# A change to a kernel

A Trainium2 kernel in raw Bass. Each change is traced through the code before it is run; then its result is given, and at the end why.

## The inputs

From the reference program:

~~~python
kernel_name = 'mk_prb_d1_jaxref_r4_d640e3'
~~~

The reference program's inputs, by name, type and shape:

~~~text
L0_attn_hidden_states: float32 [16, 512, 256]
L0_attn_up_w: float32 [512, 256]
L0_attn_gate_w: float32 [512, 256]
L0_attn_conv_w: float32 [512, 4]
L0_attn_conv_b: float32 [512]
L0_attn_q_w: float32 [64, 512]
L0_attn_k_w: float32 [64, 512]
L0_attn_g_w: float32 [64, 512]
L0_attn_g_b: float32 [64]
L0_attn_tau_w: float32 [64, 512]
L0_attn_tau_b: float32 [64]
L0_attn_ig_w1: float32 [16, 512]
L0_attn_ig_w2: float32 [512, 16]
L0_attn_ig_b2: float32 [512]
L0_attn_residual_weight: float32 [512]
L0_attn_norm_weight: float32 [512]
L0_attn_down_w: float32 [256, 512]
L0_ffn_w1_w: float32 [1024, 256]
L0_ffn_w1_s: float32 [1024]
L0_ffn_w2_w: float32 [1024, 256]
L0_ffn_w2_s: float32 [1024]
L0_ffn_h1_w: float32 [1024, 1024]
L0_ffn_h1_s: float32 [1024]
L0_ffn_h2_w: float32 [1024, 1024]
L0_ffn_h2_s: float32 [1024]
L0_ffn_w3_w: float32 [256, 1024]
L0_ffn_w3_s: float32 [256]
~~~

## The kernel

This version passes the check below. Parts that the changes do not touch are left out, as marked.

~~~python
# ... lines 1 to 3 stand in the diff
from concourse import mybir
F32 = mybir.dt.float32
F32R = mybir.dt.float32r
ALU = mybir.AluOpType
ACT = mybir.ActivationFunctionType
P = 128
B, T, H = 16, 512, 256
DI, K, R, W = 512, 64, 16, 4
F = 1024
CH = 128
NC = 2
N = CH * NC
HALVES = T // N
HB, DB, FB = H // P, DI // P, F // P
LEVELS = 7
UP = CH // 2
MOVING = 3 * CH // 2
STEP = (32, 8, 2)
# ... lines 22 to 37 stand in the diff
    e = (np.cos(np.pi * (np.arange(400) + 0.5) / 400) + 1) / 2
    c = np.polynomial.Chebyshev.fit(e, np.log1p(e) / e, LOG_DEG, domain=[0, 1])
    return [float(x) for x in c.convert(kind=np.polynomial.Polynomial).coef]
class Signal:
    def __init__(self, sem, per_half, primed=0):
        self.sem, self.n, self.primed = sem, per_half, primed
    def at(self, half, k=None):
        seq, place = half
        k = self.n if k is None else k
        return seq * (HALVES * self.n) + (place * self.n + k + self.primed)
class SeqSignal:
    def __init__(self, sem, per_seq):
        self.sem, self.n = sem, per_seq
    def at(self, seq, k=None):
        return seq * self.n + (self.n if k is None else k)
def layer_program(nc, x, stage_w, ig1t, ig2t, convw, convb, projb, resw, normw, s1, s2, sh1, sh2, s3, ident,
                  masks, out):
    ctx = ExitStack()
    with ctx:
        def sb(name, shape, dt=F32):
            return ctx.enter_context(nc.sbuf_tensor(name, shape, dt))
        def sig(name, per_half, primed=0):
# ... lines 60 to 62 left out
        def sem(name):
            return ctx.enter_context(nc.semaphore(name))
        def at_same_place(name, shape, dt, place):
            return nc.alloc_sbuf_tensor_at(name, shape, dt, offset=place)
# ... lines 67 to 72 left out
        wwhole_place = next_place()
        wwhole = sb("wwhole", [P, len(WHOLE), STAGE], F32R)
        whi = sb("whi", [P, len(SPLIT), STAGE], F32R)
        wlo = sb("wlo", [P, len(SPLIT), STAGE], F32R)
        combs = sb("combs", [P, HB, 2, R], F32R)
        ig1w = sb("ig1w", [P, DB, R])
        ig2s = sb("ig2s", [ZK, DI], F32R)
        convw_s = sb("convw_s", [P, DB, W])
        convb_s = sb("convb_s", [P, DB])
        projb_s = sb("projb_s", [P, 1])
        projb_half = sb("projb_half", [P, 1])
        resw_s = sb("resw_s", [P, DB])
        normw_s = sb("normw_s", [P, DB])
        s1_s, s2_s = sb("s1_s", [P, FB]), sb("s2_s", [P, FB])
        sh1_s, sh2_s = sb("sh1_s", [P, FB]), sb("sh2_s", [P, FB])
        s3_s = sb("s3_s", [P, H])
        ident_s = sb("ident_s", [P, P])
        pair_mask = sb("pair_mask", [P, UP])
        in_block = [sb(f"in_block{m}", [P, CH // m]) for m in (2, 8, 32)]
        sub_block = [sb(f"sub_block{m}", [P, 4]) for m in (2, 8)]
# ... lines 93 to 98 stand in the diff
        xin = sb("xin", [P, HALVES, NC, H])
        lie_off(7)
        xnth, xntl = sb("xnth", [P, HB, N], F32R), sb("xntl", [P, HB, N], F32R)
# ... lines 102 to 110 stand in the diff
        raw = sb("raw", [P, 2, 2, N])
        xbuf = sb("xbuf", [P, DB, W - 1 + N])
        shift = sb("shift", [P, DB, N])
        lie_off(7)
        parth, partl = sb("parth", [P, DB, N], F32R), sb("partl", [P, DB, N], F32R)
        sgate = sb("sgate", [P, DB, N])
        zs = sb("zs", [ZK, N], F32R)
        v = sb("v", [P, NC, DI])
        small = sb("small", [P, UP + 8 * CH])
        work = sb("work", [P, DB * N + NC * H + N])
        tanhv = work[:, 0:NC * DI].rearrange("p (c d) -> p c d", c=NC)
        lev_k = [work[:, i * CH:(i + 1) * CH] for i in range(3)]
        lev_q = [work[:, 3 * CH + 2 * MOVING + UP:4 * CH + 2 * MOVING + UP],
                 work[:, 3 * CH:3 * CH + MOVING], work[:, 3 * CH + MOVING:3 * CH + 2 * MOVING]]
        lev_1 = work[:, 3 * CH + 2 * MOVING:3 * CH + 2 * MOVING + UP]
        near = work[:, CH:3 * CH + 2 * MOVING + UP]
# ... lines 127 to 132 stand in the diff
        kdq = sb("kdq", [P, N], F32R)
        kd, qhl = kdq[:].rearrange("p (c a k) -> p c a k", c=NC, a=2), kdq[:]
        state_low, state = mixed[0:K, 0:DI], mixed[0:K, DI:2 * DI]
        stats = sb("stats", [P, NC, 6])
# ... lines 137 to 142 stand in the diff
        fb = [ctx.enter_context(nc.psum_tensor(f"fb{i}", [P, 512], F32)) for i in range(4)]
        abx = ctx.enter_context(nc.psum_tensor("ab", [P, 4, 512], F32))
# ... lines 145 to 155 stand in the diff
        up_mm, z_mm, l1_mm, gate_mm = sig("up_mm", 2), sig("z_mm", 1), sig("l1_mm", FB), sig("gate_mm", 2)
        xt_mm, ig_mm, pr_mm, dg_mm = sig("xt_mm", NC), sig("ig_mm", NC), sig("pr_mm", 1), sig("dg_mm", 1)
# ... lines 158 to 160 left out
        rs_mm, ln_mm, w3_mm = sig("rs_mm", 1), sig("ln_mm", 1, 1), sig("w3_mm", 1, 1)
# ... lines 162 to 184 left out
        msq_d, fin_d, stat_d, var_d, xn_d, ln_lo = (sig("msq_d", 1, 1), sig("fin_d", 5, 5), sig("stat_d", 3, 3),
# ... lines 186 to 189 left out
        q_s, k_s, bsum, t1, t2, t3, t4, t5 = (small[:, UP + i * CH:UP + (i + 1) * CH] for i in range(8))
        pair_q, kg = small[:, 0:UP + CH], t4
# ... lines 192 to 204 stand in the diff
        def later(ap, m, r):
            return ap.rearrange("p (s t) -> p s t", t=4 * m)[:, :, (r + 1) * m:]
        def streamed(ap, m, r):
            first, n = (0, 3, 5)[r] * CH // 4, (3 - r) * CH // 4
            return ap[..., first:first + n].rearrange("p (s t) -> p s t" if len(ap.shape) == 2 else "p c (s t) -> p c s t", t=(3 - r) * m)
        def rounds(engine):
            return nc.Fori(0, B - 1, engines=[engine.engine], hint_back_edge=True)
        block = ctx.enter_context(nc.Block())
# ... lines 213 to 230 stand in the diff
                if i < 2:
                    sp.wait_ge(w3_mm.sem, w3_mm.at((seq, p - 1)))
                else:
                    used, m_used = LOADS[i - 2]
                    mm = {"w1": l1_mm, "h1": h1_mm, "h2": h2_mm}[used]
                    sp.wait_ge(mm.sem, mm.at(me, m_used + 1))
                if name == "w3":
                    src, dst = stage_w[CHUNKS.index(f"w3{m}")], stream[:, i % 2, :]
                else:
                    first, n = CHUNKS.index(name + "0"), 4 if name == "w1" else FB
                    src = stage_w[first:first + n, :, m * P:(m + 1) * P].rearrange("k p o -> p k o")
                    dst = stream[:, i % 2, 0:n * P].rearrange("p (k o) -> p k o", k=n)
                sp.dma_start(dst, src).then_inc(stream_in[i % 2], 16)
            def half(seq, p, last, exact):
                me = (seq, p)
                if not (last and p == HALVES - 1):
                    if p == 0:
                        sp.wait_ge(x_out[1], seq * 16 + 16)
                        sp.dma_start(xin[:, 1, :, :], x[seq * HALVES + 1]).then_inc(x_in[1], 16)
                    else:
# ... lines 251 to 258 stand in the diff
                with rounds(sp) as seq:
                    for p in range(HALVES):
                        half(seq, p, False, exact)
                for p in range(HALVES):
                    half(B - 1, p, True, exact)
            sp.wait_ge(flag_dve, 2)
            inexact_weights = sp.value_load(general[0:1, 0:1])
# ... lines 266 to 271 stand in the diff
        @block.gpsimd
        def _(pool):
            pool.memset(minus_half[:], -0.5).then_inc(prep_pool, 1)
            pool.memset(ones[:], 1.0).then_inc(prep_pool, 1)
            pool.memset(xbuf[:], 0.0).then_inc(prep_pool, 1)
            pool.memset(later_k[:], 1.0).then_inc(prep_pool, 1)
            pool.wait_ge(prep_pool, 1)
            def normalise(me):
                pool.wait_ge(var_d.sem, var_d.at(me))
                pool.tensor_tensor(rstd[:], varp[:], minus_half[:], ALU.pow).then_inc(rstd_d.sem, 1)
            def half(seq, p, last):
                me = (seq, p)
                pool.wait_ge(qk_ev.sem, qk_ev.at(me, 2 * NC))
                pool.tensor_tensor(k_sq[:], k_s, k_s, ALU.mult).then_inc(ksq_d.sem, 1)
                pool.wait_ge(ss_d.sem, ss_d.at(me))
                pool.tensor_tensor(rkn[:], ssk[:], minus_half[:], ALU.pow).then_inc(rkn_d.sem, 1)
                if not (last and p == HALVES - 1):
                    normalise(me)
                pool.wait_ge(msq_d.sem, msq_d.at(me))
                pool.tensor_tensor(rms[:], msq[:], minus_half[:], ALU.pow).then_inc(rms_d.sem, 1)
# ... lines 292 to 298 left out
        def _(pe):
# ... lines 300 to 308 left out
            def ffn_weight(exact, name, k, m):
# ... lines 310 to 316 left out
                return stream[:, LOADS.index((name, m)) % 2, k * P:(k + 1) * P]
            def loaded(exact, me, name, m):
                if not exact:
# ... lines 320 to 342 stand in the diff
                    pe.wait_ge(kd_lo.sem, kd_lo.at(me[0]))
                for h in range(HB):
# ... lines 345 to 357 stand in the diff
                    pe.matmul(ab[2][0:R, 0:N], combs[:, k, 0, :], xl[:, k, :], start=False, stop=False)
                pe.matmul(ab[2][0:Z, 0:N], both[1], xh[:, 1, :], start=False, stop=True).then_inc(z_mm.sem, 1)
                for b in range(2):
                    pe.wait_ge(o_d.sem, o_d.at(prev, b + 1))
                    for m in (2 * b, 2 * b + 1):
                        pairs = []
                        for k in range(HB):
                            pairs += three(*split_w("up", k, m * P, (m + 1) * P, DI), xh[:, k, :], xl[:, k, :])
                        mm = wide(ab[b][:, (m % 2) * N:(m % 2 + 1) * N], pairs)
                    mm.then_inc(up_mm.sem, 1)
                def layer1(m):
# ... lines 369 to 372 left out
                    elif m >= 4:
                        pe.wait_ge(l1_d.sem, l1_d.at(me, m - 3))
                    loaded(exact, me, "w1", m)
# ... lines 376 to 381 stand in the diff
                    mm.then_inc(l1_mm.sem, 1)
                def gate(b):
                    if b == 0:
                        pe.wait_ge(z_lo.sem, z_lo.at(me))
                    else:
                        pe.wait_ge(fin_d.sem, fin_d.at(prev))
                    for m in (2 * b, 2 * b + 1):
                        pairs = []
                        for k in range(HB):
# ... lines 391 to 398 stand in the diff
                    if c == 1:
# ... lines 400 to 405 stand in the diff
                        input_gate(0)
                    layer1(m)
                for c in range(NC):
                    pe.wait_ge(x_ev.sem, x_ev.at(me))
                    for d in range(DB):
                        mm = pe.transpose(ab[c][:, d * P:(d + 1) * P], xbuf[:, d, W - 1 + c * CH:W - 1 + (c + 1) * CH], ident_s[:])
                    mm.then_inc(xt_mm.sem, 1)
                input_gate(1)
# ... lines 414 to 419 stand in the diff
                        lo = j * DI + k * P
# ... lines 421 to 426 stand in the diff
                    for k in range(FB):
# ... lines 428 to 430 left out
                        for m in range(outs):
                            wb = ffn_weight(exact, name, k, m)
                            mm = wide(fb[m // 2][:, (m % 2) * N:(m % 2 + 1) * N], [(wb, a) for a in parts(exact, ih[:, k, :], il[:, k, :])],
# ... lines 434 to 537 left out
                for c in range(NC):
# ... lines 539 to 543 left out
                    mm = wide(ab[3][:, c * H:(c + 1) * H], pairs)
                mm.then_inc(dn_mm.sem, 1)
                pe.wait_ge(sqsum_d.sem, sqsum_d.at(me))
                pe.wait_ge(gelu2_d.sem, gelu2_d.at(me, 4))
                for c in range(NC):
                    mm = pe.matmul(fb[1][:, c:c + 1], sqsum[:, c * CH:(c + 1) * CH], ones[:, 0:1], start=True, stop=True)
                mm.then_inc(rs_mm.sem, 1)
# ... lines 551 to 559 stand in the diff
            pe.wait_ge(flag_dve, 2)
            inexact_weights = pe.value_load(general[0:1, 0:1])
# ... lines 562 to 566 left out
        def _(act):
            def ln_high(me):
                act.wait_ge(ln_mm.sem, ln_mm.at(me))
# ... lines 570 to 596 stand in the diff
                        act.wait_ge(halo_d.sem, halo_d.at(prev))
                    act.activation(xbuf[:, 2 * b:2 * b + 2, W - 1:], ab[b][:].rearrange("p (d t) -> p d t", d=2), ACT.Copy).then_inc(x_ev.sem, 1)
                    act.wait_ge(x_ev.sem, x_ev.at(me, b + 1))
                    for d in (2 * b, 2 * b + 1):
                        act.activation(shift[:, d, :], xbuf[:, d, 0:N], ACT.Identity, bias=convb_s[:, d:d + 1],
                                       scale=convw_s[:, d, 0:1]).then_inc(tap0.sem, 1)
                act.wait_ge(z_mm.sem, z_mm.at(me))
                for part in (0, 2):
                    act.activation(zs[Z * part:Z * (part + 1), :], ab[2][0:Z, 0:N], ACT.Copy).then_inc(z_ev.sem, 1)
                def high(src, dst, b, done):
                    act.activation(dst[:, 2 * b:2 * b + 2, :], src, ACT.Copy).then_inc(done.sem, 1)
# ... lines 608 to 613 stand in the diff
                    if m >= 4:
                        act.wait_ge(l1_d.sem, l1_d.at(me, m - 3))
                    act.activation(silu1[:, m % 4, :], fb[m % 4][:, 0:N], ACT.Silu, scale=s1_s[:, m:m + 1]).then_inc(silu_d.sem, 1)
# ... lines 617 to 619 left out
                def gate(b):
                    act.wait_ge(gate_mm.sem, gate_mm.at(me, b + 1))
                    act.activation(sgate[:, 2 * b:2 * b + 2, :], ab[2 + b][:].rearrange("p (d t) -> p d t", d=2), ACT.Silu).then_inc(gate_ev.sem, 1)
# ... lines 623 to 646 stand in the diff
                                   scale=0.5).then_inc(qk_ev.sem, 1)
                act.preload_act_table_set("natural_log_exp_and_others")
# ... lines 649 to 651 left out
                for c in range(NC):
                    act.activation(k_s[rows(c), :], ab[2][K:P, c * CH:(c + 1) * CH], ACT.Copy).then_inc(qk_ev.sem, 1)
# ... lines 654 to 698 left out
                for b in range(4):
# ... lines 700 to 704 left out
                    if b == 0:
                        act.wait_ge(att_d.sem, att_d.at(me))
                        act.activation(att[:, 1, :], att[:, 1, :], ACT.Copy, scale=rkn[:, 1:2]).then_inc(att_sc.sem, 1)
                        act.activation(atth[:, 0, :], att[:, 0, :], ACT.Copy, scale=rkn[:, 0:1]).then_inc(att_hi.sem, 1)
                    if b == 2 and p == 0:
                        act.wait_ge(su_mm.sem, su_mm.at(seq))
                        act.activation(state_low, ab[3][rows(1), :], ACT.Copy).then_inc(st_copy.sem, 1)
                if not (last and p == HALVES - 1):
                    ln_high(me)
                act.activation(sq[:], sgate[:], ACT.Square).then_inc(sq_d.sem, 1)
                if p == 0:
# ... lines 716 to 727 stand in the diff
            for s in (o_d, fin_d, msq_d, halo_d, w3_mm):
                dve.sem_inc(s.sem, s.primed)
            def low(dst, src, hi):
                return dve.tensor_tensor(dst, src, hi.bitcast(F32), ALU.subtract)
            def statistics(me):
                seq, p = me
                if p == -1:
                    nxt = 0
                    dve.wait_ge(x_in[0], 16)
                else:
                    nxt = 1 - p
                    dve.wait_ge(x_in[nxt], seq * 16 + (16 if p == 0 else 32))
                for c in range(NC):
                    dve.bn_stats(stats[:, c, :], xin[:, nxt, c, :]).then_inc(stat_d.sem, 1)
            def variances(me):
                for c in range(NC):
                    ag = dve.bn_aggr(mv[:, c, :], stats[:, c, :])
                ag.then_inc(stat_d.sem, 1)
                dve.wait_ge(stat_d.sem, stat_d.at(me, 3))
                dve.tensor_scalar(varp[:], mv[:, :, 1], EPS, None, ALU.add).then_inc(var_d.sem, 1)
            def normalise(me):
                seq, p = me
                nxt = 0 if p == -1 else 1 - p
                dve.wait_ge(rstd_d.sem, rstd_d.at(me))
                for c in range(NC):
                    ts = dve.tensor_scalar(xn[:, c, :], xin[:, nxt, c, :], mv[:, c, 0:1], rstd[:, c:c + 1], ALU.subtract, ALU.mult)
                ts.then_inc(xn_d.sem, 1)
# ... lines 755 to 812 stand in the diff
                    dve.wait_ge(silu_d.sem, silu_d.at(me, m + 1))
                    dve.scalar_tensor_tensor(raw[:, (m // 2) % 2, m % 2, :], fb[m % 4][:, N:2 * N], s2_s[:, m:m + 1],
                                             silu1[:, m % 4, :], ALU.mult, ALU.mult).then_inc(l1_d.sem, 1)
                def hid0(b):
                    dve.wait_ge(hid0_hi.sem, hid0_hi.at(me, b + 1))
                    low(hid0l[:, 2 * b:2 * b + 2, :], raw[:, b % 2, :, :], hid0h[:, 2 * b:2 * b + 2, :]).then_inc(hid0_lo.sem, 1)
                def conv(j):
                    for d in range(DB):
                        if j == 1:
                            dve.wait_ge(tap0.sem, tap0.at(me, d + 1))
                        else:
                            dve.wait_ge(conv_d.sem, conv_d.at(me, (j - 2) * DB + d + 1))
                        dve.scalar_tensor_tensor(shift[:, d, :], xbuf[:, d, j:j + N], convw_s[:, d, j:j + 1], shift[:, d, :],
                                                 ALU.mult, ALU.add).then_inc(conv_d.sem, 1)
                conv(1)
# ... lines 828 to 848 stand in the diff
                    ins.then_inc(gs.sem, 1)
# ... lines 850 to 1043 left out
                if p == 0:
                    dve.wait_ge(st_hi.sem, st_hi.at(seq))
                    low(statel[rows(0), :], state, stateh[rows(0), :])
                    low(statel[rows(1), :], state, stateh[rows(0), :]).then_inc(st_lo.sem, 1)
                dve.wait_ge(rs_mm.sem, rs_mm.at(me))
                dve.tensor_scalar(msq[:], fb[1][:, 0:NC], 1.0 / DI, EPS, ALU.mult, ALU.add).then_inc(msq_d.sem, 1)
                dve.wait_ge(fin_d.sem, fin_d.at(me, 3))
                dve.wait_ge(rms_d.sem, rms_d.at(me))
# ... lines 1052 to 1062 stand in the diff
    from concourse import mybir as _mybir
    from concourse.bass_utils import run_bass_kernel_spmd as _run
    a = {n.removeprefix("L0_"): _np.asarray(v) for n, v in inputs.items()}
    def blocks(w):
# ... lines 1067 to 1070 left out
    up, w3 = a["attn_up_w"], blocks(a["ffn_w3_w"])
# ... lines 1072 to 1080 left out
    masks = _np.zeros((P, LEVELS, UP), _np.float32)
# ... lines 1082 to 1103 left out
    for name, v in arrays.items():
        arrays[name] = v = _np.ascontiguousarray(v)
        args.append(nc.dram_tensor(name, v.shape, _mybir.dt.from_np(v.dtype), kind="ExternalInput").ap())
# ... lines 1107 to 1111 left out
~~~

## The check

Each version is built for the chip and then run in the instruction-level simulator with its race detector on. The run must end, and the outputs must be finite and agree with the reference within bounds. A version can fail by a data race, a semaphore race, a deadlock, NaN or inf, wrong values, a read of memory that it has not written, or a refusal by the build. The simulator fills memory that was never written with NaN and refuses most reads of bytes that still belong to an earlier tile.

## Change 1, to the kernel above

~~~diff
--- before.py
+++ after.py
@@ -1,3 +1,4 @@
+import itertools
 from contextlib import ExitStack
 import concourse.bass as bass
 import numpy as np
@@ -22,16 +23,20 @@
 EPS = 1e-5
 KEPS2 = 1e-24
 STAGE = 1024
-SLOTS = 8
 LOG_DEG = 10
-CHUNKS = (["up"] + [f"w1{k}" for k in range(2)] + [f"w2{k}" for k in range(2)] + ["gate", "proj"]
-          + [f"h1{k}" for k in range(5)] + ["comb"] + [f"h1{k}" for k in range(5, 8)] + ["down"]
-          + [f"h2{k}" for k in range(8)] + ["w30", "w31"])
+CHUNKS = (["up", "comb", "gate"] + [f"{w}{k}" for w in ("w1", "w2") for k in range(2)] + ["proj"]
+          + [f"h1{k}" for k in range(8)] + ["down"] + [f"h2{k}" for k in range(8)] + ["w30", "w31"])
+ROUNDED = ("up", "comb", "gate", "proj", "down")
 Z = 2 * R
 ZB = 3 * Z
 ZK = ZB + 2
-COMB = CHUNKS.index("comb")
 SPLIT = {"up": 0, "gate": 1, "proj": 2, "down": 3}
+ACT_FLAGS = {"first": ("w20", "w21"), 0: ("h10",), 1: ("h12",), 2: ("h13",), 3: ("h15",), 4: ("h16",), 5: ("h17",)}
+ACT_LAST = ("down", "h20", "h22", "h24", "h26", "w31")
+DVE_FLAGS = {0: ("w10",), 2: ("w11",), 3: ("h11",), 6: ("h14",)}
+DVE_LAST = ("tables", "h21", "down", "h23", "h25", "h27", "w30")
+ACT_FLAGGED, DVE_FLAGGED = (sum(len(names) for names in flags.values()) + len(ends) - 1
+                            for flags, ends in ((ACT_FLAGS, ACT_LAST), (DVE_FLAGS, DVE_LAST[1:])))
 LOADS = [(n, m) for n in ("w1", "h1", "h2") for m in range(FB)] + [("w3", 0), ("w3", 1)]
 WHOLE = {n: i for i, n in enumerate(c for c in CHUNKS if c not in SPLIT and c != "comb")}
 def log1p_ratio():
@@ -93,6 +98,7 @@
         ones = sb("ones", [P, CH])
         minus_half = sb("minus_half", [P, NC])
         stream = at_same_place("stream", [P, 2, STAGE], F32, wwhole_place)
+        wplain = at_same_place("wplain", [P, len(WHOLE), STAGE], F32, wwhole_place)
         inexact = sb("inexact", [P, len(WHOLE)])
         inexact_sum = sb("inexact_sum", [P, 1])
         general = sb("general", [1, 1], mybir.dt.int32)
@@ -102,9 +108,9 @@
         hid0h, hid0l = sb("hid0h", [P, FB, N], F32R), sb("hid0l", [P, FB, N], F32R)
         hid1_place = next_place()
         hid1h, hid1l = sb("hid1h", [P, FB, N], F32R), sb("hid1l", [P, FB, N], F32R)
-        stage_more = at_same_place("stage_more", [P, 2, STAGE], F32, hid1_place)
-        ig2raw = at_same_place("ig2raw", [ZK, DI], F32, hid1_place + 4 * FB * N)
+        stage = at_same_place("stage", [P, 4, STAGE], F32, hid1_place)
         mixed = sb("mixed", [P, 4 * N])
+        ig2raw = mixed[0:ZK, 0:DI]
         silu1 = mixed[:].rearrange("p (a t) -> p a t", a=4)
         mprod = mixed[:, 0:NC * UP].rearrange("p (c u) -> p c u", c=NC)
         ffn = mixed[:, 0:NC * H].rearrange("p (c h) -> p c h", c=NC)
@@ -127,6 +133,7 @@
         sq = work[:, 0:DB * N].rearrange("p (d t) -> p d t", d=DB)
         xn = work[:, DB * N:DB * N + NC * H].rearrange("p (c h) -> p c h", c=NC)
         sqsum = work[:, DB * N + NC * H:]
+        xplain = work[:, DB * N:DB * N + HB * N].rearrange("p (h t) -> p h t", h=HB)
         att = sb("att", [P, NC, CH])
         atth, attl = sb("atth", [P, 2, CH], F32R), sb("attl", [P, 2, CH], F32R)
         stateh, statel = sb("stateh", [P, DI], F32R), sb("statel", [P, DI], F32R)
@@ -137,6 +144,7 @@
         mv = sb("mv", [P, NC, 2])
         varp, rstd = sb("varp", [P, NC]), sb("rstd", [P, NC])
         ssk, rkn = sb("ssk", [P, NC]), sb("rkn", [P, NC])
+        flag_out = stage[:, 0:2, :]
         msq, rms = sb("msq", [P, NC]), sb("rms", [P, NC])
         later_k, earlier_q = sb("later_k", [P, 1]), sb("earlier_q", [P, 1])
         k_sq, nb = sb("k_sq", [P, CH]), sb("nb", [P, 4])
@@ -145,11 +153,11 @@
         ab = [abx[:, i, :] for i in range(4)]
         lev_out = [abx[:, 0:2, 0:CH], abx[:, 2:4, CH:CH + MOVING], abx[:, 0:2, CH:CH + MOVING]]
         pair_out = abx[:, 0:2, CH + MOVING:]
-        const_in = sem("const_in")
-        stage_in = [sem(f"stage_in{i}") for i in range(SLOTS)]
-        prep_act, prep_dve, prep_pe, prep_pool = sem("prep_act"), sem("prep_dve"), sem("prep_pe"), sem("prep_pool")
-        flag_pe, flag_dve, ig2_d = sem("flag_pe"), sem("flag_dve"), sem("ig2_d")
-        block_d = sem("block_d")
+        const_in, late_in = sem("const_in"), sem("late_in")
+        stage_in = {name: sem(f"stage_in_{name}") for name in CHUNKS}
+        rounded_hi, rounded_lo, comb_mm, prep_pool = sem("rounded_hi"), sem("rounded_lo"), sem("comb_mm"), sem("prep_pool")
+        flag_pe, flag_dve, flag_act, ig2_d, xplain_d = sem("flag_pe"), sem("flag_dve"), sem("flag_act"), sem("ig2_d"), sem("xplain_d")
+        block_d, flag_each, zs_one = sem("block_d"), sem("flag_each"), sem("zs_one")
         stream_in = [sem(f"stream_in{i}") for i in range(2)]
         x_in = [sem(f"x_in{i}") for i in range(HALVES)]
         x_out = [sem(f"x_out{i}") for i in range(HALVES)]
@@ -192,13 +200,19 @@
         nbt = nb[:, 3:4]
         e2, odd = att[:, 0, :], att[:, 1, :]
         vh, vl = (t[:].rearrange("p d t -> p (d t)").rearrange("p (c d) -> p c d", c=NC) for t in (parth, partl))
-        CONSTS = [(ig1w, ig1t), (ig2raw[ZB:ZB + 1, :], ig2t[R:R + 1, :]), (ig2raw[ZB + 1:ZK, :], ig2t[R:R + 1, :]), (convw_s, convw), (convb_s, convb), (projb_s, projb), (resw_s, resw),
-                  (normw_s, normw), (s1_s, s1), (s2_s, s2), (sh1_s, sh1), (sh2_s, sh2), (s3_s, s3), (ident_s, ident),
-                  (pair_mask, masks[:, LEVELS - 1, :])] + [(ig2raw[i * R:(i + 1) * R, :], ig2t[0:R, :]) for i in range(6)]
-        def stage_slot(n):
-            return (sgate[:].rearrange("p d t -> p (d t)"), shift[:].rearrange("p d t -> p (d t)"),
-                    v[:].rearrange("p c d -> p (c d)"), raw[:].rearrange("p a b t -> p (a b t)"), stage_more[:, 0, :], stage_more[:, 1, :],
-                    mixed[:], small[:, 0:STAGE])[n % SLOTS]
+        EARLY = ([(ident_s, ident), (ig1w, ig1t), (convw_s, convw), (convb_s, convb), (ig2raw[ZB:ZB + 1, :], ig2t[R:R + 1, :]),
+                  (ig2raw[ZB + 1:ZK, :], ig2t[R:R + 1, :])] + [(ig2raw[i * R:(i + 1) * R, :], ig2t[0:R, :]) for i in range(6)]
+                 + [(s1_s, s1), (s2_s, s2)])
+        LATE = [(projb_s, projb), (normw_s, normw), (resw_s, resw), (sh1_s, sh1), (sh2_s, sh2), (s3_s, s3),
+                (pair_mask, masks[:, LEVELS - 1, :])]
+        def stage_of(name):
+            if name == "comb":
+                return small[:, 0:STAGE]
+            return stage[:, ("up", "gate", "proj", "down").index(name), :] if name in SPLIT else wplain[:, WHOLE[name], :]
+        def low_bits(name):
+            return stage_of(name).bitcast(mybir.dt.uint16).rearrange("p (o two) -> p o two", two=2)[:, :, 0]
+        def is_rounded(name):
+            return ROUNDED.index(name) + 1
         def rows(c):
             return slice(c * K, (c + 1) * K)
         kx, qs = t3[rows(1), :], small[rows(0), UP + 4 * CH:UP + 6 * CH].rearrange("p (c t) -> p c t", c=NC)
@@ -213,18 +227,17 @@
         @block.sync
         def _(sp):
             sp.sem_inc(x_out[1], 16)
-            loaded = 0
-            for n in range(len(CHUNKS)):
-                if n >= SLOTS:
-                    sp.wait_ge(prep_act, n - SLOTS + 1)
-                    sp.wait_ge(prep_dve, n - SLOTS + 1)
-                sp.dma_start(stage_slot(n), stage_w[n]).then_inc(stage_in[n % SLOTS], 16)
-                if n == 0:
+            early, late = iter(EARLY), iter(LATE)
+            def constants(some, count, landed):
+                for dst, src in itertools.islice(some, count):
+                    sp.dma_start(dst[:], src).then_inc(landed, 16)
+            for n, name in enumerate(CHUNKS):
+                sp.dma_start(stage_of(name), stage_w[n]).then_inc(stage_in[name], 16)
+                if name == "up":
                     sp.dma_start(xin[:, 0, :, :], x[0]).then_inc(x_in[0], 16)
-                for dst, src in CONSTS[loaded:loaded + (1 if n < 4 else 2)] if n else []:
-                    sp.dma_start(dst[:], src).then_inc(const_in, 16)
-                    loaded += 1
-            assert loaded == len(CONSTS)
+                constants(early, 2, const_in)
+                if n >= len(EARLY) // 2:
+                    constants(late, 1, late_in)
             def load_weights(me, i):
                 seq, p = me
                 name, m = LOADS[i]
@@ -251,8 +264,11 @@
                         sp.wait_ge(x_out[0], seq * 16 + 16)
                         sp.dma_start(xin[:, 0, :, :], x[seq * HALVES + HALVES]).then_inc(x_in[0], 16)
                 if not exact:
-                    for i in range(len(LOADS)):
+                    for i in range(FB, len(LOADS)):
                         load_weights(me, i)
+                    if not (last and p == HALVES - 1):
+                        for i in range(FB):
+                            load_weights((seq, p + 1), i)
                 sp.wait_ge(fin_d.sem, fin_d.at(me))
                 sp.dma_start(out[seq * HALVES + p], xin[:, p, :, :]).then_inc(x_out[p], 16)
             def sequences(exact):
@@ -266,6 +282,7 @@
             with sp.If(inexact_weights == 0):
                 sequences(True)
             with sp.Else():
+                sp.wait_ge(l1_mm.sem, l1_mm.at((0, 0)))
                 sequences(False)
             sp.wait_ge(x_out[0], B * 16)
             sp.wait_ge(x_out[1], B * 16 + 16)
@@ -320,23 +337,9 @@
                     seq, p = me
                     i = LOADS.index((name, m))
                     per_half = len(LOADS) // 2
-                    pe.wait_ge(stream_in[i % 2], seq * (16 * HALVES * per_half) + 16 * (p * per_half + i // 2 + 1))
+                    pe.wait_ge(stream_in[i % 2], seq * (16 * HALVES * per_half) + 16 * (p * per_half + i // 2 + 1 - FB // 2))
             def parts(exact, *aps):
                 return aps if exact else tuple(a.bitcast(F32) for a in aps)
-            up, w10 = whi[:, SPLIT["up"], :], wwhole[:, WHOLE["w10"], :]
-            def plain(bank, count):
-                for i in range(count):
-                    w, t = i // 2 % 6 * P, i % 2 * N
-                    pe.matmul(fb[bank][:, 0:N], up[:, w:w + P], w10[:, t:t + N], start=(i == 0), stop=(i == count - 1))
-            pe.wait_ge(prep_act, CHUNKS.index("w10") + 1)
-            plain(3, 34)
-            pe.wait_ge(const_in, 16 * len(CONSTS))
-            pe.wait_ge(stage_in[COMB % SLOTS], 16 * (COMB // SLOTS + 1))
-            for h in range(HB):
-                for d in range(DB):
-                    mm = pe.matmul(ab[0][:, h * R:(h + 1) * R], stage_slot(COMB)[:, d * H + h * P:d * H + (h + 1) * P],
-                                   ig1w[:, d, :], start=(d == 0), stop=(d == DB - 1))
-            mm.then_inc(prep_pe, 1)
             def ln_transpose(me, first=False):
                 pe.wait_ge(xn_d.sem, xn_d.at(me))
                 if not first and me[1] == 0:
@@ -345,13 +348,22 @@
                     for c in range(NC):
                         mm = pe.transpose(ab[2][:, h * N + c * CH:h * N + (c + 1) * CH], xn[:, c, h * P:(h + 1) * P], ident_s[:])
                 mm.then_inc(ln_mm.sem, 1)
+            pe.wait_ge(const_in, 16 * len(EARLY))
+            pe.wait_ge(stage_in["comb"], 16)
+            for h in range(HB):
+                for d in range(DB):
+                    mm = pe.matmul(ab[0][:, h * R:(h + 1) * R], stage_of("comb")[:, d * H + h * P:d * H + (h + 1) * P],
+                                   ig1w[:, d, :], start=(d == 0), stop=(d == DB - 1))
+            mm.then_inc(comb_mm, 1)
             ln_transpose((0, -1), True)
-            plain(2, 96)
-            def half(seq, p, last, exact):
+            def before(seq, p, exact, first=False):
                 me, prev = (seq, p), (seq, p - 1)
                 xh, xl = xnth, xntl
                 pe.wait_ge(ln_hi.sem, ln_hi.at(prev))
                 pe.wait_ge(ln_lo.sem, ln_lo.at(prev))
+                if first:
+                    pe.wait_ge(rounded_hi, is_rounded("comb"))
+                    pe.wait_ge(rounded_lo, is_rounded("comb"))
                 both = [combs[:, k, :, :].rearrange("p a r -> p (a r)") for k in range(HB)]
                 pe.matmul(ab[2][0:Z, 0:N], both[0], xh[:, 0, :], start=True, stop=False)
                 for k in range(HB):
@@ -376,6 +388,9 @@
                     for j, w in enumerate(("w1", "w2")):
                         pairs = []
                         for k in range(HB):
+                            if first:
+                                pairs.append((wplain[:, WHOLE[f"{w}{k}"], m * P:(m + 1) * P], xplain[:, k, :]))
+                                continue
                             wb = ffn_weight(exact, w, k, m)
                             pairs += [(wb, a) for a in parts(exact, xh[:, k, :], xl[:, k, :])]
                         mm = wide(fb[m % 4][:, j * N:(j + 1) * N], pairs)
@@ -391,8 +406,16 @@
                             pairs += three(*split_w("gate", k, m * P, (m + 1) * P, DI), xh[:, k, :], xl[:, k, :])
                         mm = wide(ab[2 + b][:, (m % 2) * N:(m % 2 + 1) * N], pairs)
                     mm.then_inc(gate_mm.sem, 1)
+                if first:
+                    pe.wait_ge(xplain_d, 1)
+                    for k in range(HB):
+                        for w in ("w1", "w2"):
+                            pe.wait_ge(stage_in[f"{w}{k}"], 16)
                 for m in range(4):
                     layer1(m)
+                if first:
+                    pe.wait_ge(rounded_hi, is_rounded("gate"))
+                    pe.wait_ge(rounded_lo, is_rounded("gate"))
                 gate(0)
                 gate(1)
                 def input_gate(c):
@@ -400,6 +423,8 @@
                         pe.wait_ge(gate_ev.sem, gate_ev.at(me))
                     pe.wait_ge(z_lo.sem, z_lo.at(me))
                     pe.matmul(ab[2 + c][:], zs[:, c * CH:(c + 1) * CH], ig2s[:], start=True, stop=True).then_inc(ig_mm.sem, 1)
+                if first:
+                    pe.wait_ge(ig2_d, 3)
                 for m in range(4, FB):
                     if m == FB - 2:
                         pe.wait_ge(gate_ev.sem, gate_ev.at(me, 1))
@@ -414,6 +439,9 @@
                 pe.wait_ge(shift_hi.sem, shift_hi.at(me))
                 pe.wait_ge(shift_lo.sem, shift_lo.at(me))
                 pe.wait_ge(tanh_d.sem, tanh_d.at(me, 1))
+                if first:
+                    pe.wait_ge(rounded_hi, is_rounded("proj"))
+                    pe.wait_ge(rounded_lo, is_rounded("proj"))
                 for j in range(2):
                     pairs = []
                     for k in range(DB):
@@ -421,6 +449,8 @@
                         pairs += three(whi[:, SPLIT["proj"], lo:lo + P], wlo[:, SPLIT["proj"], lo:lo + P], parth[:, k, :], partl[:, k, :])
                     mm = wide(ab[2][:, j * N:(j + 1) * N], pairs)
                 mm.then_inc(pr_mm.sem, 1)
+            def after(seq, p, last, exact):
+                me = (seq, p)
                 def hidden_first(name, ih, il, done, in_hi, in_lo, outs=2):
                     for m in range(outs):
                         loaded(exact, me, name, m)
@@ -551,9 +581,12 @@
             def sequences(exact):
                 with rounds(pe) as seq:
                     for p in range(HALVES):
-                        half(seq, p, False, exact)
-                for p in range(HALVES):
-                    half(B - 1, p, True, exact)
+                        after(seq, p, False, exact)
+                        before(seq, p + 1, exact)
+                after(B - 1, 0, True, exact)
+                before(B - 1, 1, exact)
+                after(B - 1, 1, True, exact)
+            before(0, 0, True, True)
             pe.wait_ge(prep_pool, 4)
             pe.wait_ge(flag_dve, 1)
             pe.matmul(fb[0][0:1, 0:1], inexact_sum[:], ones[:, 0:1], start=True, stop=True).then_inc(flag_pe, 1)
@@ -570,27 +603,41 @@
                 if me[1] >= 0:
                     act.wait_ge(l1_mm.sem, l1_mm.at(me))
                 act.activation(xnth[:], ab[2][:].rearrange("p (h t) -> p h t", h=HB), ACT.Copy).then_inc(ln_hi.sem, 1)
-            for n, name in enumerate(CHUNKS):
+            def round_high(name):
                 if name == "comb":
-                    act.wait_ge(const_in, 16 * len(CONSTS))
-                    act.wait_ge(prep_pe, 1)
-                    act.activation(combs[:, :, 0, :], ab[0][:, 0:HB * R].rearrange("p (h r) -> p h r", h=HB), ACT.Copy).then_inc(prep_act, 1)
-                    continue
-                if n == COMB + 6:
-                    ln_high((0, -1))
-                act.wait_ge(stage_in[n % SLOTS], 16 * (n // SLOTS + 1))
+                    act.wait_ge(comb_mm, 1)
+                    act.activation(combs[:, :, 0, :], ab[0][:, 0:HB * R].rearrange("p (h r) -> p h r", h=HB), ACT.Copy).then_inc(rounded_hi, 1)
+                    return
+                act.wait_ge(stage_in[name], 16)
                 if name == "down":
+                    act.wait_ge(late_in, 16 * len(LATE))
                     for d in range(DB):
-                        mul = act.activation(whi[:, SPLIT[name], d * H:(d + 1) * H], stage_slot(n)[:, d * H:(d + 1) * H], ACT.Copy,
+                        mul = act.activation(whi[:, SPLIT[name], d * H:(d + 1) * H], stage_of(name)[:, d * H:(d + 1) * H], ACT.Copy,
                                              scale=normw_s[:, d:d + 1])
-                    mul.then_inc(prep_act, 1)
-                elif name in SPLIT:
-                    act.activation(whi[:, SPLIT[name], :], stage_slot(n), ACT.Copy).then_inc(prep_act, 1)
+                    mul.then_inc(rounded_hi, 1)
                 else:
-                    act.activation(wwhole[:, WHOLE[name], :], stage_slot(n), ACT.Copy).then_inc(prep_act, 1)
-            def half(seq, p, last):
+                    act.activation(whi[:, SPLIT[name], :], stage_of(name), ACT.Copy).then_inc(rounded_hi, 1)
+            flagged = [0]
+            def flag(name):
+                i = flagged[0] % 2
+                act.wait_ge(stage_in[name], 16)
+                if flagged[0] == 0:
+                    act.wait_ge(rounded_lo, is_rounded("gate"))
+                if flagged[0] > 1:
+                    act.wait_ge(flag_act, flagged[0] - 1)
+                act.activation(flag_out[:, i, :], low_bits(name), ACT.Copy,
+                               accum_out=inexact[:, WHOLE[name]:WHOLE[name] + 1]).then_inc(flag_act, 1)
+                flagged[0] += 1
+            def before(seq, p, first=False):
                 me, prev = (seq, p), (seq, p - 1)
-                act.preload_act_table_set("silu_and_others")
+                between = {place: names for place, names in ACT_FLAGS.items() if first}
+                def flags(place):
+                    for name in between.get(place, ()):
+                        flag(name)
+                if not first:
+                    act.preload_act_table_set("silu_and_others")
+                else:
+                    act.wait_ge(zs_one, 1)
                 for b in range(2):
                     act.wait_ge(up_mm.sem, up_mm.at(me, b + 1))
                     if b == 0:
@@ -608,6 +655,8 @@
                 def silu(m):
                     if m == 0:
                         act.wait_ge(fin_d.sem, fin_d.at(prev, 3))
+                    if m == 0 and first:
+                        act.wait_ge(ig2_d, 3)
                     act.wait_ge(l1_mm.sem, l1_mm.at(me, m + 1))
                     if m == 2 and p == 1:
                         act.wait_ge(st_lo.sem, st_lo.at(seq))
@@ -623,24 +672,35 @@
                 def input_gate(c):
                     act.wait_ge(ig_mm.sem, ig_mm.at(me, c + 1))
                     act.activation(tanhv[:, c, :], ab[2 + c][:], ACT.Tanh, scale=0.5).then_inc(tanh_d.sem, 1)
+                if first:
+                    round_high("proj")
+                    flags("first")
                 for m in range(4):
                     silu(m)
+                    flags(m)
                 gate(0)
                 hid0(0)
                 act.wait_ge(conv_d.sem, conv_d.at(me))
                 act.activation(shift[:], shift[:], ACT.Silu).then_inc(shift_d.sem, 1)
                 silu(4)
+                flags(4)
                 act.wait_ge(shift_d.sem, shift_d.at(me))
                 act.activation(parth[:], shift[:], ACT.Copy).then_inc(shift_hi.sem, 1)
                 gate(1)
                 input_gate(0)
                 hid0(1)
                 silu(5)
+                flags(5)
                 silu(6)
+                flags(6)
                 silu(7)
                 hid0(2)
                 input_gate(1)
                 hid0(3)
+            def after(seq, p, last):
+                me = (seq, p)
+                def high(src, dst, b, done):
+                    act.activation(dst[:, 2 * b:2 * b + 2, :], src, ACT.Copy).then_inc(done.sem, 1)
                 act.wait_ge(pr_mm.sem, pr_mm.at(me))
                 for c in range(NC):
                     act.activation(t3[rows(c), :], ab[2][K:P, N + c * CH:N + (c + 1) * CH], ACT.Tanh, bias=projb_half[K:P, :],
@@ -716,12 +776,26 @@
                     act.wait_ge(st_sum.sem, st_sum.at(seq))
                     act.activation(stateh[rows(0), :], state, ACT.Copy)
                     act.activation(stateh[rows(1), :], state, ACT.Copy).then_inc(st_hi.sem, 1)
-            act.wait_ge(prep_dve, len(CHUNKS))
+            act.preload_act_table_set("silu_and_others")
+            for name in ("up", "comb", "gate"):
+                round_high(name)
+            act.wait_ge(ln_mm.sem, ln_mm.at((0, -1)))
+            act.activation(xplain, ab[2][:].rearrange("p (h t) -> p h t", h=HB), ACT.Copy).then_inc(xplain_d, 1)
+            ln_high((0, -1))
+            before(0, 0, True)
+            for name in ACT_LAST:
+                if name == "down":
+                    round_high(name)
+                else:
+                    flag(name)
+            act.wait_ge(flag_each, DVE_FLAGGED + 1)
             with rounds(act) as seq:
                 for p in range(HALVES):
-                    half(seq, p, False)
-            for p in range(HALVES):
-                half(B - 1, p, True)
+                    after(seq, p, False)
+                    before(seq, p + 1)
+            after(B - 1, 0, True)
+            before(B - 1, 1)
+            after(B - 1, 1, True)
         @block.vector
         def _(dve):
             poly = log1p_ratio()
@@ -755,58 +829,41 @@
             def ln_low(me):
                 dve.wait_ge(ln_hi.sem, ln_hi.at(me))
                 low(xntl[:], ab[2][:].rearrange("p (h t) -> p h t", h=HB), xnth[:]).then_inc(ln_lo.sem, 1)
-            flags = hid0l[:].rearrange("p (a f) t -> p a (f t)", a=2)
-            for n, name in enumerate(CHUNKS):
+            def round_low(name):
+                dve.wait_ge(rounded_hi, is_rounded(name))
                 if name == "comb":
-                    dve.wait_ge(const_in, 16 * len(CONSTS))
-                    dve.wait_ge(prep_pe, 1)
-                    dve.wait_ge(prep_act, n + 1)
-                    for blocks, m in zip(in_block, (2, 8, 32)):
-                        red = dve.tensor_reduce(blocks[:], ident_s[:].rearrange("p (g r) -> p g r", r=m), mybir.AxisListType.X, ALU.add)
-                    red.then_inc(block_d, 1)
-                    dve.wait_ge(block_d, 1)
-                    for i in range(2):
-                        dve.tensor_reduce(sub_block[i][:], in_block[i][:].rearrange("p (s r) -> p r s", r=4), mybir.AxisListType.X, ALU.add)
-                    dve.wait_ge(prep_pool, 4)
-                    dve.tensor_scalar(zs[ZB:ZK, :], xbuf[ZB:ZK, 0, 0:N], -1.0, None, ALU.add)
-                    dve.tensor_copy(ig2s[:], ig2raw[:]).then_inc(ig2_d, 1)
-                    dve.wait_ge(ig2_d, 1)
-                    low(ig2s[2 * Z:ZB, :], ig2raw[2 * Z:ZB, :], ig2s[2 * Z:ZB, :])
-                    dve.scalar_tensor_tensor(ig2s[ZB:ZK, :], ig2s[ZB:ZK, :].bitcast(F32), ident_s[ZB:ZK, ZB + 1:ZK], ig2raw[ZB:ZK, :],
-                                             ALU.mult, ALU.subtract)
-                    dve.tensor_scalar(projb_half[:], projb_s[:], 0.5, None, ALU.mult)
-                    low(combs[:, :, 1, :], ab[0][:, 0:HB * R].rearrange("p (h r) -> p h r", h=HB), combs[:, :, 0, :]).then_inc(prep_dve, 1)
-                    statistics((0, -1))
-                    continue
-                if n == COMB + 1:
-                    dve.wait_ge(stat_d.sem, stat_d.at((0, -1), 2))
-                    variances((0, -1))
-                elif n == COMB + 4:
-                    normalise((0, -1))
-                elif n == COMB + 8:
-                    ln_low((0, -1))
-                dve.wait_ge(stage_in[n % SLOTS], 16 * (n // SLOTS + 1))
-                dve.wait_ge(prep_act, n + 1)
-                if name in SPLIT:
-                    if name == "down":
-                        for d in range(DB):
-                            t = slice(d * H, (d + 1) * H)
-                            st = dve.scalar_tensor_tensor(wlo[:, SPLIT[name], t], stage_slot(n)[:, t], normw_s[:, d:d + 1],
-                                                          whi[:, SPLIT[name], t].bitcast(F32), ALU.mult, ALU.subtract)
-                        st.then_inc(prep_dve, 1)
-                    else:
-                        low(wlo[:, SPLIT[name], :], stage_slot(n), whi[:, SPLIT[name], :]).then_inc(prep_dve, 1)
+                    st = low(combs[:, :, 1, :], ab[0][:, 0:HB * R].rearrange("p (h r) -> p h r", h=HB), combs[:, :, 0, :])
+                elif name == "down":
+                    dve.wait_ge(late_in, 16 * len(LATE))
+                    for d in range(DB):
+                        t = slice(d * H, (d + 1) * H)
+                        st = dve.scalar_tensor_tensor(wlo[:, SPLIT[name], t], stage_of(name)[:, t], normw_s[:, d:d + 1],
+                                                      whi[:, SPLIT[name], t].bitcast(F32), ALU.mult, ALU.subtract)
                 else:
-                    if n > 1:
-                        dve.wait_ge(prep_dve, n - 1)
-                    dve.scalar_tensor_tensor(flags[:, n % 2, :], stage_slot(n), 1.0, wwhole[:, WHOLE[name], :].bitcast(F32), ALU.mult,
-                                             ALU.not_equal, accum_out=inexact[:, WHOLE[name]:WHOLE[name] + 1]).then_inc(prep_dve, 1)
-            dve.wait_ge(prep_dve, len(CHUNKS))
-            dve.tensor_reduce(inexact_sum[:], inexact[:], mybir.AxisListType.X, ALU.add).then_inc(flag_dve, 1)
-            dve.wait_ge(flag_pe, 1)
-            dve.tensor_copy(general[:], fb[0][0:1, 0:1]).then_inc(flag_dve, 1)
-            def half(seq, p, last):
+                    st = low(wlo[:, SPLIT[name], :], stage_of(name), whi[:, SPLIT[name], :])
+                st.then_inc(rounded_lo, 1)
+            def flag(name):
+                dve.wait_ge(stage_in[name], 16)
+                dve.tensor_reduce(inexact[:, WHOLE[name]:WHOLE[name] + 1], low_bits(name), mybir.AxisListType.X, ALU.max).then_inc(flag_each, 1)
+            def tables():
+                for blocks, m in zip(in_block, (2, 8, 32)):
+                    red = dve.tensor_reduce(blocks[:], ident_s[:].rearrange("p (g r) -> p g r", r=m), mybir.AxisListType.X, ALU.add)
+                red.then_inc(block_d, 1)
+                dve.wait_ge(block_d, 1)
+                for i in range(2):
+                    dve.tensor_reduce(sub_block[i][:], in_block[i][:].rearrange("p (s r) -> p r s", r=4), mybir.AxisListType.X, ALU.add)
+            def input_gate_weights():
+                dve.tensor_copy(ig2s[:], ig2raw).then_inc(ig2_d, 1)
+                dve.wait_ge(ig2_d, 1)
+                low(ig2s[2 * Z:ZB, :], ig2raw[2 * Z:ZB, :], ig2s[2 * Z:ZB, :]).then_inc(ig2_d, 1)
+                dve.scalar_tensor_tensor(ig2s[ZB:ZK, :], ig2s[ZB:ZK, :].bitcast(F32), ident_s[ZB:ZK, ZB + 1:ZK], ig2raw[ZB:ZK, :],
+                                         ALU.mult, ALU.subtract).then_inc(ig2_d, 1)
+            def before(seq, p, first=False):
                 me, prev = (seq, p), (seq, p - 1)
+                between = {place: names for place, names in DVE_FLAGS.items() if first}
+                def flags(place):
+                    for name in between.get(place, ()):
+                        flag(name)
                 def layer1(m):
                     if m >= 4:
                         dve.wait_ge(hid0_lo.sem, hid0_lo.at(me, m // 2 - 1))
@@ -828,21 +885,32 @@
                 dve.wait_ge(z_ev.sem, z_ev.at(me))
                 low(zs[Z:2 * Z, :], ab[2][0:Z, 0:N], zs[0:Z, :]).then_inc(z_lo.sem, 1)
                 conv(2)
+                if first:
+                    input_gate_weights()
                 layer1(0)
+                flags(0)
                 layer1(1)
                 conv(3)
+                if first:
+                    round_low("proj")
                 layer1(2)
+                flags(2)
                 layer1(3)
+                flags(3)
                 hid0(0)
                 layer1(4)
                 dve.wait_ge(shift_hi.sem, shift_hi.at(me))
                 low(partl[:], shift[:], parth[:]).then_inc(shift_lo.sem, 1)
                 layer1(5)
+                flags(5)
                 hid0(1)
                 layer1(6)
+                flags(6)
                 layer1(7)
                 hid0(2)
                 hid0(3)
+            def after(seq, p, last):
+                me = (seq, p)
                 step = [0]
                 def done(ins):
                     step[0] += 1
@@ -1052,11 +1120,39 @@
                 for c in range(NC):
                     dve.scalar_tensor_tensor(xin[:, p, c, :], ab[3][:, c * H:(c + 1) * H], rms[:, c:c + 1], xin[:, p, c, :],
                                              ALU.mult, ALU.add).then_inc(fin_d.sem, 1)
+            dve.wait_ge(prep_pool, 4)
+            dve.tensor_scalar(zs[ZB:ZK, :], xbuf[ZB:ZK, 0, 0:N], -1.0, None, ALU.add).then_inc(zs_one, 1)
+            statistics((0, -1))
+            dve.wait_ge(stat_d.sem, stat_d.at((0, -1), 2))
+            variances((0, -1))
+            round_low("up")
+            normalise((0, -1))
+            round_low("comb")
+            round_low("gate")
+            ln_low((0, -1))
+            before(0, 0, True)
+            for name in DVE_LAST:
+                if name == "down":
+                    round_low(name)
+                elif name == "tables":
+                    dve.wait_ge(const_in, 16 * len(EARLY))
+                    tables()
+                    dve.wait_ge(late_in, 16 * len(LATE))
+                    dve.tensor_scalar(projb_half[:], projb_s[:], 0.5, None, ALU.mult).then_inc(flag_each, 1)
+                else:
+                    flag(name)
+            dve.wait_ge(flag_each, DVE_FLAGGED + 1)
+            dve.wait_ge(flag_act, ACT_FLAGGED)
+            dve.tensor_reduce(inexact_sum[:], inexact[:], mybir.AxisListType.X, ALU.add).then_inc(flag_dve, 1)
+            dve.wait_ge(flag_pe, 1)
+            dve.tensor_scalar(general[:], fb[0][0:1, 0:1], 1.0, None, ALU.min).then_inc(flag_dve, 1)
             with rounds(dve) as seq:
                 for p in range(HALVES):
-                    half(seq, p, False)
-            for p in range(HALVES):
-                half(B - 1, p, True)
+                    after(seq, p, False)
+                    before(seq, p + 1)
+            after(B - 1, 0, True)
+            before(B - 1, 1)
+            after(B - 1, 1, True)
 def kernel(**inputs):
     import numpy as _np
     import concourse.bacc as _bacc
~~~

### Trace

1. Hunks in order.
- Imports and constants: `CHUNKS` is reordered, `SLOTS` and `COMB` go, the flag tables arrive.
- `wplain` is a new F32 alias at `wwhole_place`. `stage` [P,4,1024] sits at `hid1_place`. `ig2raw` moves into `mixed`. `xplain` overlays `xn` in `work`. `flag_out` is `stage[:,0:2]`.
- Semaphores: one `stage_in` per chunk, plus `late_in`, `rounded_hi/lo`, `comb_mm`, `flag_act`, `flag_each`, `xplain_d`, `zs_one`.
- `EARLY`, `LATE`, `stage_of`, `low_bits`.
- SP: loads without slot waits; streamed w1 loads shifted one half ahead; a new wait in `Else`.
- PE: `loaded` count lowered by `FB // 2`; warm-up matmuls removed; `half` split into `before`/`after`; `before(0,0)` hoisted.
- ACT: `round_high`, `flag`; the copy into `wwhole` removed; rotated loop.
- DVE: `round_low`, `flag`, `tables`, `input_gate_weights`; `general` via `min`; rotated loop.

2. Counts. `CHUNKS` has 3+4+1+8+1+8+2 = 27 names. `EARLY` has 6+6+2 = 14 entries, two per chunk, so it is issued by n=6. `LATE` has 7, issued at n=7..13. The waits are 224 and 112, the full totals. `ACT_FLAGGED` = 8+6−1 = 13; ACT flags w20, w21, six h1 chunks and five of `ACT_LAST`, 13 in all. `DVE_FLAGGED` = 4+6−1 = 9; DVE flags w10, w11, h11, h14, h21, h23, h25, h27, w30, 9 in all, plus the `projb_half` increment, 10 = `DVE_FLAGGED + 1`. 13+9 = 22 = `len(WHOLE)`, each column of `inexact` written once. The counts agree.

3. Rounding order. ACT issues up, comb, gate, proj, down, giving `rounded_hi` 1..5. DVE issues the same order for `rounded_lo`. Both match `ROUNDED`. `round_low("up")` waits only on `rounded_hi` ≥ 1, which follows ACT's `stage_in["up"]` wait, so the DMA is ordered through ACT.

4. Deadlock in the prologue? DVE: statistics, variances, `round_low("up")`, `normalise` (Pool's `rstd_d`; the Pool prologue is left out), then comb, gate, `ln_low`. ACT: up, comb (needs `comb_mm`, which depends only on DMAs), gate, then `ln_mm`, which needs `xn_d` from `normalise`. `normalise` needs only `rounded_hi` 1. In `before(0,0)` ACT waits `ig2_d` 3 at `silu(0)`; DVE reaches `input_gate_weights` after conv(1), `z_ev` and conv(2), all fed by ACT work issued before `silu(0)`. `round_low("proj")` needs `rounded_hi` 4, issued before `silu(0)`. No cycle appears.

5. `ab[0]` reuse. The comb result is read by ACT and DVE; PE's up matmuls overwrite `ab[0]` only after `pe.wait_ge(rounded_lo, is_rounded("comb"))`. That wait also covers `wlo` for up (value 1). ACT and DVE do not read the bank together, because `round_low` waits `rounded_hi` 2 first.

6. `ab[2]` and `xplain`. ACT writes `xplain`, bytes of `xn`, after `ln_mm.at((0,-1))`, when PE's transposes have read `xn`. DVE's `ln_low` reads `ab[2]` after `ln_hi`, which the later ACT instruction raises; the Trainium skill, page "PSUM — Partial Sum Buffer", states that the ScalarE queue is strict FIFO. `tanhv` occupies `work[0:1024]` and `xplain` `work[1024:1536]`, so they are disjoint. The next `xn` write follows much later DVE waits on `silu_d`, behind `l1_mm`. Closed by `pe.wait_ge(xplain_d, 1)` for the read.

7. `flag_out` over staged up and gate. The first flag waits `rounded_lo` ≥ 3, so DVE has finished reading slots 0 and 1, and ACT's own reads are covered since `rounded_lo` 3 follows `rounded_hi` 3. Flag j>1 waits `flag_act` ≥ j−1, ordering the reuse of slot j%2. Slots 2 and 3 (proj, down) are untouched. `hid1h/l` are first written in `after(0,0)`: ACT passes `flag_each` 10, whose later increments (h23 onward) follow `round_low("down")` on DVE; DVE passes `flag_act` 13. Ordered.

8. `ig2raw` against `silu1`. `silu1[:,0]` and `[:,1]` cover `mixed[0:512]`. `silu(0)` waits `ig2_d` 3, all three DVE readers. The DMA into `ig2raw` is ordered by PE's `const_in` wait, then `comb_mm`, `rounded_hi` 2, DVE. `small[0:1024]` (comb stage) is read by PE before `comb_mm`; its later writers sit in `after`.

9. `zs`. ACT writes rows 0:32 and 64:96 after `zs_one`; DVE wrote rows 96:98 from `xbuf`, which ACT overwrites only after that same wait. Closed.

10. Rotated loop. `before(seq, 2)` stands for `before(seq+1, 0)`. `Signal.at((seq,2),k)` = seq·2n + 2n + k, equal to `at((seq+1,0),k)`, so signal values carry over. The test `if m == 2 and p == 1` is false for p=2 as for p=0. Is there a `p == 0` test inside `before`? None in the printed lines; `ln_transpose` and the state code stay in `after` with p in {0,1}. The bodies of `layer1` for m<4 on PE and of ACT `hid0` are partly left out. `Fori(0,15)` gives before(0,1)…before(14,2), then before(15,1): 32 halves with the hoisted one.

11. Streaming path. Per parity half (0,0) loads 9 rather than 13, hence `- FB // 2`: i=8 gives 16·(4+1−4) = 16, the first load. For w1 of (0,1), i=0: 16·(13+1−4) = 160, the tenth load. Consistent. `stream` overlays w10/w20, guarded by `l1_mm.at((0,0))`; the flag reads precede `flag_dve` 2.

12. Who writes `wwhole`? The removed line `act.activation(wwhole[:, WHOLE[name], :], stage_slot(n), ACT.Copy)` was its only visible writer. Now the DMA lands in `wplain`, a different tensor on the same bytes, typed F32, with no rounding producer. `before(0,0,first)` reads `wplain` itself, which is sound. The exact branch calls `ffn_weight(True, ...)`; its exact body is left out (lines 310 to 316) and the diff does not touch it. The diff removes `w10 = wwhole[...]` and adds no other reader, and the exact branch pairs the weight with F32R `xh`/`xl`, so the unchanged helper still takes `wwhole`, the F32R tensor the old ACT copy filled for it. The first such read is the h1 matmul in `after(0,0)`. Under the name `wwhole` nothing was ever written; the bytes belong to `wplain`. The check refuses most reads of bytes belonging to another tile. The old `stream` alias was written by DMA and read under its own name, so it is no precedent. A builder check on unrounded float32r inputs could also act; the Trainium skill does not say.

13. Which branch runs? The old flag compared the staged weight with its F32R-rounded copy; the new one tests the low 16 bits. If the weights are bf16-representable, `general` is 0 and the exact branch reads `wwhole`. If not, the streaming branch reads only `stream`. The input generator is not printed; the kernel's tuned path is the exact one, which makes it the likelier branch. ACT `Copy` on uint16 with `accum_out` is a new operand form; the Trainium skill does not say whether the build accepts it.

14. Forecast. Counts, orderings and the rotation close. The open fault is the read of `wwhole` with no writer under that name, met in `after(0,0)` on every schedule of the exact branch. A build refusal (float32r operand without rounding, or the uint16 accumulate) would come earlier but rests on unknown builder behaviour. A race in unseen lines ranks below. The expected first failure is a read of memory holding another tensor's data.

Verdict before the run: it reads memory that it has not written, or goes out of bounds (chance of passing: 36 in 100).

### Result

The version read memory that it had not written, or went out of bounds.

~~~text
RuntimeError: Attempt to read data for sbuf tensor wwhole (id: 6) accessed memory that's potentially conflicting with
  - wplain_50 (line 71, 
~~~

## Why change 1 failed

Another version passed the same check. Against the failing version (the hunks that bear on the fault; 3 others are left out):

~~~diff
--- before.py
+++ after.py
@@ -31,12 +31,12 @@
 ZB = 3 * Z
 ZK = ZB + 2
 SPLIT = {"up": 0, "gate": 1, "proj": 2, "down": 3}
-ACT_FLAGS = {"first": ("w20", "w21"), 0: ("h10",), 1: ("h12",), 2: ("h13",), 3: ("h15",), 4: ("h16",), 5: ("h17",)}
-ACT_LAST = ("down", "h20", "h22", "h24", "h26", "w31")
-DVE_FLAGS = {0: ("w10",), 2: ("w11",), 3: ("h11",), 6: ("h14",)}
-DVE_LAST = ("tables", "h21", "down", "h23", "h25", "h27", "w30")
-ACT_FLAGGED, DVE_FLAGGED = (sum(len(names) for names in flags.values()) + len(ends) - 1
-                            for flags, ends in ((ACT_FLAGS, ACT_LAST), (DVE_FLAGS, DVE_LAST[1:])))
+ACT_FLAGS = {"first": ("w10", "w11", "w20", "w21"), 0: ("h10",), 1: ("h11",), 2: ("h12",), 3: ("h13",), 4: ("h14",), 5: ("h15",), 6: ("h16",)}
+ACT_LAST = ("h17", "down", "h20", "h22", "h23", "h25", "h26", "w30")
+DVE_ROUNDS = {1: ("h10",), 2: ("h11",), 3: ("h12",), 4: ("h13",), 5: ("h14",), 6: ("h15",), 7: ("h16",)}
+DVE_FLAGS = ("h21", "h24", "h27", "w31")
+DVE_LAST = ("tables", "w10", "w11", "w20", "w21", "h17", "down", "h21", "h20", "h22", "h24", "h23", "h27", "h25", "h26", "w31", "w30")
+ACT_FLAGGED = [name for names in (*ACT_FLAGS.values(), ACT_LAST) for name in names if name != "down"]
 LOADS = [(n, m) for n in ("w1", "h1", "h2") for m in range(FB)] + [("w3", 0), ("w3", 1)]
 WHOLE = {n: i for i, n in enumerate(c for c in CHUNKS if c not in SPLIT and c != "comb")}
 def log1p_ratio():
@@ -157,7 +157,8 @@
         stage_in = {name: sem(f"stage_in_{name}") for name in CHUNKS}
         rounded_hi, rounded_lo, comb_mm, prep_pool = sem("rounded_hi"), sem("rounded_lo"), sem("comb_mm"), sem("prep_pool")
         flag_pe, flag_dve, flag_act, ig2_d, xplain_d = sem("flag_pe"), sem("flag_dve"), sem("flag_act"), sem("ig2_d"), sem("xplain_d")
-        block_d, flag_each, zs_one = sem("block_d"), sem("flag_each"), sem("zs_one")
+        block_d, flag_each, zs_one, rounded_whole, projb_d = (sem("block_d"), sem("flag_each"), sem("zs_one"), sem("rounded_whole"),
+                                                              sem("projb_d"))
         stream_in = [sem(f"stream_in{i}") for i in range(2)]
         x_in = [sem(f"x_in{i}") for i in range(HALVES)]
         x_out = [sem(f"x_out{i}") for i in range(HALVES)]
@@ -842,9 +845,14 @@
                 else:
                     st = low(wlo[:, SPLIT[name], :], stage_of(name), whi[:, SPLIT[name], :])
                 st.then_inc(rounded_lo, 1)
-            def flag(name):
-                dve.wait_ge(stage_in[name], 16)
-                dve.tensor_reduce(inexact[:, WHOLE[name]:WHOLE[name] + 1], low_bits(name), mybir.AxisListType.X, ALU.max).then_inc(flag_each, 1)
+            def round_whole(name):
+                if name in DVE_FLAGS:
+                    dve.wait_ge(stage_in[name], 16)
+                    dve.tensor_reduce(inexact[:, WHOLE[name]:WHOLE[name] + 1], low_bits(name), mybir.AxisListType.X, ALU.max).then_inc(flag_each, 1)
+                    dve.wait_ge(flag_each, DVE_FLAGS.index(name) + 1)
+                else:
+                    dve.wait_ge(flag_act, ACT_FLAGGED.index(name) + 1)
+                dve.tensor_copy(wwhole[:, WHOLE[name], :], wplain[:, WHOLE[name], :]).then_inc(rounded_whole, 1)
             def tables():
                 for blocks, m in zip(in_block, (2, 8, 32)):
                     red = dve.tensor_reduce(blocks[:], ident_s[:].rearrange("p (g r) -> p g r", r=m), mybir.AxisListType.X, ALU.add)
@@ -860,10 +868,10 @@
                                          ALU.mult, ALU.subtract).then_inc(ig2_d, 1)
             def before(seq, p, first=False):
                 me, prev = (seq, p), (seq, p - 1)
-                between = {place: names for place, names in DVE_FLAGS.items() if first}
-                def flags(place):
+                between = {place: names for place, names in DVE_ROUNDS.items() if first}
+                def round_some(place):
                     for name in between.get(place, ()):
-                        flag(name)
+                        round_whole(name)
                 def layer1(m):
                     if m >= 4:
                         dve.wait_ge(hid0_lo.sem, hid0_lo.at(me, m // 2 - 1))
@@ -888,25 +896,27 @@
                 if first:
                     input_gate_weights()
                 layer1(0)
-                flags(0)
                 layer1(1)
+                round_some(1)
                 conv(3)
                 if first:
                     round_low("proj")
                 layer1(2)
-                flags(2)
+                round_some(2)
                 layer1(3)
-                flags(3)
+                round_some(3)
                 hid0(0)
                 layer1(4)
+                round_some(4)
                 dve.wait_ge(shift_hi.sem, shift_hi.at(me))
                 low(partl[:], shift[:], parth[:]).then_inc(shift_lo.sem, 1)
                 layer1(5)
-                flags(5)
+                round_some(5)
                 hid0(1)
                 layer1(6)
-                flags(6)
+                round_some(6)
                 layer1(7)
+                round_some(7)
                 hid0(2)
                 hid0(3)
             def after(seq, p, last):
@@ -1138,11 +1148,12 @@
                     dve.wait_ge(const_in, 16 * len(EARLY))
                     tables()
                     dve.wait_ge(late_in, 16 * len(LATE))
-                    dve.tensor_scalar(projb_half[:], projb_s[:], 0.5, None, ALU.mult).then_inc(flag_each, 1)
+                    dve.tensor_scalar(projb_half[:], projb_s[:], 0.5, None, ALU.mult).then_inc(projb_d, 1)
                 else:
-                    flag(name)
-            dve.wait_ge(flag_each, DVE_FLAGGED + 1)
-            dve.wait_ge(flag_act, ACT_FLAGGED)
+                    round_whole(name)
+            dve.wait_ge(flag_each, len(DVE_FLAGS))
+            dve.wait_ge(flag_act, len(ACT_FLAGGED))
+            dve.wait_ge(rounded_whole, len(WHOLE))
             dve.tensor_reduce(inexact_sum[:], inexact[:], mybir.AxisListType.X, ALU.add).then_inc(flag_dve, 1)
             dve.wait_ge(flag_pe, 1)
             dve.tensor_scalar(general[:], fb[0][0:1, 0:1], 1.0, None, ALU.min).then_inc(flag_dve, 1)
~~~

The check refuses most reads of bytes that belong to another tensor; the rule comes from the check's description, and the message names the pair: `wwhole` read, `wplain` owner.

In the passing kernel `act.activation(wwhole[:, WHOLE[name], :], stage_slot(n), ACT.Copy)` filled `wwhole` under its own name. Change 1 removes it, and `stage_of` sends the 22 `WHOLE` chunks by DMA into `wplain`, an F32 alias at `wwhole_place`. No printed line writes `wwhole` any more. `before(0, 0, True, True)` reads `wplain` and is legal. The refused read is likely the first exact-branch matmul through `ffn_weight`, the h1 layer in `after(0, 0)`; the message does not name the instruction.

The repair adds `round_whole`, with `dve.tensor_copy(wwhole[:, WHOLE[name], :], wplain[:, WHOLE[name], :])`, each copy waiting first on its chunk's flag (`flag_act` or `flag_each`). It covers 7 chunks from `DVE_ROUNDS` and 15 from `DVE_LAST`, 22 in all. `dve.wait_ge(rounded_whole, len(WHOLE))` precedes `flag_dve`, which PE waits on before the branch. This gives `wwhole` a real, ordered writer rather than renaming the read.

On a chip the bytes already hold the weights, with zero low halves in the exact branch; whether TensorE needs float32r written by a rounding producer is left open, and it was not run.

The trace in hindsight. Step 12 decided it: the removed ACT copy was the only printed writer of `wwhole`. It rested on the left-out body of `ffn_weight`; the message confirms `wwhole` is read. Step 13 guessed the exact branch, which the message makes likely. Step 10 rested partly on left-out bodies.

Step 11 misnames a chunk: `stream` is [P, 2, STAGE] at `wwhole_place` and `WHOLE` numbers w10, w11, w20, w21 in that order, so it overlays w10 and w11, not w10 and w20; the guard it names, `l1_mm.at((0, 0))`, covers both. The counts 27, 14, 7, 13, 9, 10, 22 and 160 recount.

The build accepted both the uint16 `Copy` with `accum_out` and, in this kernel, the float32r operand `wwhole` with no write under its own name, which settles for this version the refusals left open in steps 12 to 14. The passing version's DVE flags still read `low_bits(name)`. The trace named no second fault.

To carry over. When a change moves a load onto an alias made by `at_same_place` and drops the copy into the original tensor, list every reader of the original name, unchanged helpers included, and find a write under that name ordered before the first read.
